# Re-timing of the expert-weight range scans within the attention schedule

A Trainium2 kernel in raw Bass, reviewed for correctness before it was run.

## The reference

~~~python
import numpy as np
import jax
import jax.numpy as jnp
def _softmax(x, axis=-1):
    return jax.nn.softmax(x, axis=axis)
def _gelu(x):
    return jax.nn.gelu(x, approximate=True)
def _silu(x):
    return jax.nn.silu(x)
def _sigmoid(x):
    return jax.nn.sigmoid(x)
def _layernorm(x, axis=-1, eps=1e-05):
    m = jnp.mean(x, axis=axis, keepdims=True)
    v = jnp.var(x, axis=axis, keepdims=True)
    return (x - m) / jnp.sqrt(v + eps)
def _scatter_add(tgt, idx, src, axis=0):
    return tgt.at[idx].add(src)
def _segment_sum(src, seg, n):
    return jax.ops.segment_sum(src, seg, n)
kernel_name = 'mk_flamingo_gated_d1_seqx_r4_ee61b5'
def setup_inputs(seed: int=0):
    np.random.seed(seed)
    _w = jnp.asarray
    def _rec_inputs():
        import jax
        import jax.numpy as jnp
        _rk = jax.random.key(seed)
        x = -0.0002928 + 1 * jax.random.normal(jax.random.fold_in(_rk, 1), (4, 512, 256), jnp.float32)
        _lenS = 512 - jax.random.randint(jax.random.fold_in(_rk, 7), (4,), 0, max(1, 512 // 4) + 1, jnp.int32)
        _lenS2 = 512 - jax.random.randint(jax.random.fold_in(_rk, 8), (4,), 0, max(1, 512 // 4) + 1, jnp.int32)
        _ctx_1024P = jax.random.normal(jax.random.fold_in(_rk, 11), (4, 16, 256), jnp.float32)
        _ctx_1024c = jax.random.dirichlet(jax.random.fold_in(_rk, 511), 0.3 * jnp.ones((16,), jnp.float32), (4, 512))
        _ctx_1024t = jnp.einsum('bsk,bkd->bsd', _ctx_1024c, _ctx_1024P)
        _ctx_1024t = _ctx_1024t * jax.lax.rsqrt(jnp.mean(jnp.square(_ctx_1024t)) + 1e-12) * 0.953939
        ctx_1024 = -1.39393e-06 + 0.999914 * (_ctx_1024t + 0.3 * jax.random.normal(jax.random.fold_in(_rk, 611), (4, 512, 256), jnp.float32))
        _g = jax.random.normal(jax.random.fold_in(_rk, 9001), (2, 1), jnp.float32)
        _g = jnp.sign(_g) * jnp.maximum(jnp.abs(_g), 1.0) + (_g == 0) * 1.0
        g_xattn = _g[0]
        g_ffn = _g[1]
        return (x, ctx_1024, g_xattn, g_ffn)
    x, ctx_1024, g_xattn, g_ffn = _rec_inputs()
    def _L0_xattn_setup():
        import jax, jax.numpy as jnp
        import numpy as np
        B, T, N_EMBD, N_HEAD = (2, 512, 256, 16)
        HEAD = N_EMBD // N_HEAD
        WINDOW = 64
        key = jax.random.key(seed)
        kq, kk, kv, kw = jax.random.split(key, 4)
        q = jax.random.normal(kq, (B, T, N_EMBD), dtype=jnp.float32)
        k = jax.random.normal(kk, (B, T, N_EMBD), dtype=jnp.float32)
        v = jax.random.normal(kv, (B, T, N_EMBD), dtype=jnp.float32)
        W_proj = jax.random.normal(kw, (N_EMBD, N_EMBD), dtype=jnp.float32) * (1.0 / np.sqrt(N_EMBD))
        b_proj = jnp.zeros((N_EMBD,), dtype=jnp.float32)
        return {'q': q, 'k': k, 'v': v, 'W_proj': W_proj, 'b_proj': b_proj}
    _L0_xattn_all = _L0_xattn_setup()
    _L0_xattn_in = {k: v for k, v in _L0_xattn_all.items() if k in ('W_proj', 'b_proj')}
    del _L0_xattn_all
    def _L0_ffn_setup():
        import jax, jax.numpy as jnp
        import numpy as np
        B, T, D, I, E, K = (2, 512, 256, 512, 8, 2)
        key = jax.random.key(seed)
        ks = jax.random.split(key, 5)
        s_d = 1.0 / np.sqrt(D)
        s_i = 1.0 / np.sqrt(I)
        return {'x': jax.random.normal(ks[0], (B, T, D), dtype=jnp.float32), 'Wg': jax.random.normal(ks[1], (E, D), dtype=jnp.float32) * s_d, 'W1': jax.random.normal(ks[2], (E, I, D), dtype=jnp.float32) * s_d, 'W2': jax.random.normal(ks[3], (E, I, D), dtype=jnp.float32) * s_d, 'W3': jax.random.normal(ks[4], (E, D, I), dtype=jnp.float32) * s_i}
    _L0_ffn_all = _L0_ffn_setup()
    _L0_ffn_in = {k: v for k, v in _L0_ffn_all.items() if k in ('Wg', 'W1', 'W2', 'W3')}
    del _L0_ffn_all
    return {'x': x, 'ctx_1024': ctx_1024, 'g_xattn': g_xattn, 'g_ffn': g_ffn, 'L0_xattn_W_proj': _L0_xattn_in['W_proj'], 'L0_xattn_b_proj': _L0_xattn_in['b_proj'], 'L0_ffn_Wg': _L0_ffn_in['Wg'], 'L0_ffn_W1': _L0_ffn_in['W1'], 'L0_ffn_W2': _L0_ffn_in['W2'], 'L0_ffn_W3': _L0_ffn_in['W3']}
def reference(x, ctx_1024, g_xattn, g_ffn, L0_xattn_W_proj, L0_xattn_b_proj, L0_ffn_Wg, L0_ffn_W1, L0_ffn_W2, L0_ffn_W3):
    import jax
    import jax.numpy as jnp
    def _L0_xattn_ref(q, k, v, W_proj, b_proj):
        import jax, jax.numpy as jnp
        import numpy as np
        B, T, N_EMBD, N_HEAD = (2, 512, 256, 16)
        HEAD = N_EMBD // N_HEAD
        WINDOW = 64
        Bsz, Tlen, _ = q.shape
        qh = q.reshape(Bsz, Tlen, N_HEAD, HEAD).transpose(0, 2, 1, 3)
        kh = k.reshape(Bsz, Tlen, N_HEAD, HEAD).transpose(0, 2, 1, 3)
        vh = v.reshape(Bsz, Tlen, N_HEAD, HEAD).transpose(0, 2, 1, 3)
        scale = 1.0 / np.sqrt(HEAD)
        scores = jnp.einsum('bhqd,bhkd->bhqk', qh, kh) * scale
        idx = jnp.arange(Tlen)
        dist = jnp.abs(idx[None, :] - idx[:, None])
        scores = jnp.where(dist[None, None] > WINDOW, -jnp.inf, scores)
        attn = jax.nn.softmax(scores, axis=-1)
        y = jnp.einsum('bhqk,bhkd->bhqd', attn, vh)
        y = y.transpose(0, 2, 1, 3).reshape(Bsz, Tlen, N_EMBD)
        return y @ W_proj.T + b_proj
    def _L0_ffn_ref(x, Wg, W1, W2, W3):
        import jax, jax.numpy as jnp
        import numpy as np
        B, T, D, I, E, K = (2, 512, 256, 512, 8, 2)
        scores = jnp.einsum('btd,ed->bte', x, Wg)
        topk_scores, topk_idx = jax.lax.top_k(scores, K)
        topk_probs = jax.nn.softmax(topk_scores, axis=-1)
        h1 = jnp.einsum('btd,eid->btei', x, W1)
        h2 = jnp.einsum('btd,eid->btei', x, W2)
        h = jax.nn.silu(h1) * h2
        expert_out = jnp.einsum('btei,edi->bted', h, W3)
        gating = jnp.sum(jax.nn.one_hot(topk_idx, E, dtype=x.dtype) * topk_probs[..., None], axis=-2)
        return jnp.einsum('bte,bted->btd', gating, expert_out)
    x = x + jnp.tanh(g_xattn[0]) * _L0_xattn_ref(_layernorm(x, axis=-1), ctx_1024, ctx_1024, L0_xattn_W_proj, L0_xattn_b_proj)
    x = x + jnp.tanh(g_ffn[0]) * _L0_ffn_ref(_layernorm(x, axis=-1), L0_ffn_Wg, L0_ffn_W1, L0_ffn_W2, L0_ffn_W3)
    return x
_drawn_inputs = setup_inputs
def setup_inputs(seed=0):
    import zlib
    import numpy as np
    out = dict(_drawn_inputs(seed))
    spreads = {'L0_xattn_b_proj': (0.0, 0.1)}
    factors = {}
    for name, (base, spread) in spreads.items():
        noise = np.random.default_rng([zlib.crc32(name.encode()), seed]).standard_normal(out[name].shape)
        drawn = base * np.exp(spread * noise) if base else spread * noise
        out[name] = jnp.asarray(drawn.astype(out[name].dtype))
    for name, factor in factors.items():
        out[name] = (out[name] * factor).astype(out[name].dtype)
    return out
~~~

## The kernel before

This version passed the check below.

Parts that the change does not touch are left out, as marked.

~~~python
from contextlib import ExitStack
import numpy as np
import concourse.bass as bass
from concourse import mybir
F32 = mybir.dt.float32
BF16 = mybir.dt.bfloat16
F16 = mybir.dt.float16
U32 = mybir.dt.uint32
I32 = mybir.dt.int32
ALU = mybir.AluOpType
ACT = mybir.ActivationFunctionType
AX = mybir.AxisListType
P = 128
B, T, D = 4, 512, 256
H, HD, WINDOW = 16, 16, 64
E, FI, TOPK = 8, 512, 2
NTOK = B * T
TPB = T // P
NT = NTOK // P
DB, FB = D // P, FI // P
EPS = 1e-5
Q_SCALE = 1.0 / HD ** 0.5
QUAD = 32
BAND = QUAD + 2 * WINDOW
PARTS = 6 * HD
ROWS = PARTS + 3
GROUP = 4
NG = H // GROUP
SLOTS_OF = (((0, 1, 2), (3, 5), (4,)), ((2, 3, 4), (1, 5), (0,)))
NEG = -1e30
REGION = NTOK + P
NTILES = NTOK * TOPK // P + E - 1
SPARE = E - 1
ROW = D + 2
CHUNK = DB * FI
NCHUNKS = 3 * E
STAGES = (0, 1, 2, 0, 1, 2, 0, 1, 3, 4, 5, 6, 2, 0, 1, 3)
def stage_of(i):
    n = i - E
    before = [m for m in range(n) if STAGES[m] == STAGES[n]]
    return STAGES[n], len(before) + 1, before[-1] + E if before else (E - 1 if STAGES[n] == 2 else None)
X_SCALE = 2.0 ** 11
SPLIT_ORDER = ([(0, e) for e in range(E)] + [(w, e) for w in (1, 2) for e in range(E // 2)] +
               [(w, e) for w in (1, 2) for e in range(E // 2, E)])
SLOTS = TOPK * NTOK
C_ID, C_MS, C_MT = 0, P, P + 3 * BAND
C_UP = C_MT + 2 * P
C_ONE = C_UP + P
NCB = C_ONE + P
C_IOTA, C_REG = NCB, NCB + E
C_TILE = C_REG + E
C_DEST = C_TILE + NTILES
C_P = C_DEST + NT
NCF = C_P + 1
SHEADS = [(0, 3), (3, 3), (6, 3), (9, 3), (12, 2), (14, 2)]
NS = len(SHEADS)
P_BUFS = 3
PAIR = 2
def constants():
    c = np.zeros((P, NCF), np.float32)
    p = np.arange(P)
    c[:, C_ID:C_ID + P] = np.eye(P)
    for kind in range(3):
        ms = c[:, C_MS + kind * BAND:C_MS + (kind + 1) * BAND]
        col = np.arange(BAND)[None, :]
        q = (p % QUAD)[:, None]
        ms[(col < q) | (col > q + 2 * WINDOW)] = NEG
        key = (p // QUAD * QUAD)[:, None] - WINDOW + col
        if kind == 0:
            ms[key < 0] = NEG
        if kind == 2:
            ms[key >= P] = NEG
    col = np.arange(2 * P)[None, :]
    mt = c[:, C_MT:C_MT + 2 * P]
    mt[(col < p[:, None]) | (col > p[:, None] + 2 * WINDOW)] = NEG
    c[:, C_UP:C_UP + P] = p[:, None] < p[None, :]
    c[:, C_ONE:C_ONE + P] = 1.0
    c[:, C_IOTA:C_IOTA + E] = np.arange(E)
    c[:, C_REG:C_REG + E] = np.arange(E) * REGION
    c[:, C_TILE:C_TILE + NTILES] = np.arange(NTILES)
    c[:, C_DEST:C_DEST + NT] = TOPK * (np.arange(NT)[None, :] * P + p[:, None])
    c[:, C_P] = p
    pad = np.zeros((E + SPARE, P, ROW), np.float32)
    pad[:, :, D] = SLOTS + np.arange(E + SPARE)[:, None] * P + p[None, :]
    return c, pad
SCAN_UNIT = (6, 7, 8, 9, 10, 11, 12, 13)
PREPARE = {2: ["ln1"], 3: ["xn"], 4: ["qturn"], 13: ["kpart1"], 14: ["ksplit", "qpart1"], 15: ["qsplit"]}
def prepare(b, names):
    made = {"kpart1": ("part1", b, 0), "ksplit": ("split", b, 0), "qpart1": ("part1", b, 1), "qsplit": ("split", b, 1)}
    return [made.get(name, (name, b)) for name in names]
def schedule():
    steps = [("ln1", 0), ("part1", 0, 0), ("split", 0, 0), ("stack", 0, 0), ("xn", 0), ("vcopy", 0), ("qturn", 0),
             ("part1", 0, 1), ("split", 0, 1), ("stack", 0, 1), ("ln1", 1), ("xn", 1)]
    between = {2: [("part1", 1, 0)], 6: [("split", 1, 0), ("stack", 1, 0), ("vcopy", 1)],
               10: [("qturn", 1), ("part1", 1, 1)], 13: [("split", 1, 1), ("stack", 1, 1)]}
    for u in range(NS * TPB):
        steps += [("smax", 0, u)] + between.get(u, [])
    steps += [("mrow", 0), ("mturn", 0)]
    splits = 0
    for b in range(B):
        first, last = (1, 12) if b == 0 else (5, 13)
        taken = 0
        for v in range(4 * NG):
            due = taken
            if b + 1 < B and first <= v:
                due = min(NS * TPB, -(-NS * TPB * (v + 1 - first) // (last - first)))
            banks = [("smax", b + 1, u) for u in range(taken, due)]
            taken = due
            steps.append(("score", b, v, 0))
            if b == B - 1 and splits:
                steps.append(("wlow", splits - 1))
            steps += banks[0:1]
            steps.append(("score", b, v, 1))
            steps += banks[1:2]
            if v >= 1:
                steps.append(("pv", b, v - 1))
                if v % 4 == 0:
                    steps.append(("yout", b, v // 4 - 1))
                if v % 4 == 1 and v > 1:
                    steps.append(("yturn", b, v // 4 - 1))
                    steps.append(("ynorm", b, v // 4 - 1))
            elif b > 0:
                steps.append(("pv", b - 1, 4 * NG - 1))
                steps.append(("yout", b - 1, NG - 1))
            steps += banks[2:]
            if b > 0:
                steps += post(b - 1, v)
            if 2 <= b + 1 < B and v == 0:
                steps += [("stack", b + 1, 0), ("stack", b + 1, 1), ("vcopy", b + 1)]
            if b + 1 < B and v == last - 1:
                steps.append(("mrow", b + 1))
            if b + 1 < B and v == last:
                steps.append(("mturn", b + 1))
            if b < B - 1:
                steps += [("wscan", E * b + e) for e in range(E) if SCAN_UNIT[e] == v]
                if b == B - 2:
                    steps += {14: [("wpower",)]}.get(v, [])
            else:
                steps += {0: [("wturn",)], 1: [("wcast",)]}.get(v, [])
                if v >= 2:
                    steps.append(("whigh", splits))
                    splits += 1
            if b + 2 < B:
                steps += prepare(b + 2, PREPARE.get(v, []))
    steps.append(("pv", B - 1, 4 * NG - 1))
    steps.append(("yout", B - 1, NG - 1))
    b = B - 1
    highs, lows = iter(range(splits, NCHUNKS)), iter(range(splits - 1, NCHUNKS))
    last = [("yturn", b, NG - 1), "high", ("ynorm", b, NG - 1), ("pturn", b, 0), ("pturn", b, 1), "high", "low", "low",
            ("proj", b, 0), "high", "low", ("proj", b, 1), ("ln2", b), "high", "low", ("xn2", b), "high", ("gturn", b, 0),
            ("gturn", b, 1), "high", "low", ("gate", b, 0), ("gate", b, 1), ("top2", b, 0), ("rank", b, 0),
            ("gates", b, 0), "high", "low", ("top2", b, 1), ("rank", b, 1), ("gates", b, 1), ("send", b, 0),
            ("send", b, 1), ("table",)]
    for step in last:
        steps.append(("whigh", next(highs)) if step == "high" else ("wlow", next(lows)) if step == "low" else step)
    steps += [("whigh", i) for i in highs] + [("wlow", i) for i in lows]
    return steps
def routed(b, part):
    if b == B - 1:
        return TPB // 2 * part, TPB // 2 * (part + 1), b + part
    return 0, TPB, b
def post(b, v):
    steps = [[], [("yturn", b, NG - 1), ("ynorm", b, NG - 1)], [("pturn", b, 0)], [("proj", b, 0), ("pturn", b, 1)],
             [("proj", b, 1)], [("ln2", b)], [("xn2", b)], [("gturn", b, 0)], [("gate", b, 0)], [("gturn", b, 1)],
             [("gate", b, 1)], [("top2", b, 0)], [("rank", b, 0), ("gates", b, 0), ("send", b, 0)]]
    return steps[v] if v < len(steps) else []
def build(nc, x, ctx_in, ctx_t, g_xattn, g_ffn, wp, bp, wg, w1, w2, w3, cst, pad, ones, out, xs, yt):
    steps = schedule()
    pm_use = {}
    for step in steps:
        if step[0] in ("wturn", "wcast", "mturn", "yturn", "pturn", "proj", "gturn", "gate", "rank"):
            pm_use[step] = len(pm_use) + 1
    with ExitStack() as stack:
        def sb(name, shape, dt=F32):
            return stack.enter_context(nc.sbuf_tensor(name, shape, dt))
        def bank(name, n=1):
            return stack.enter_context(nc.psum_tensor(name, [P, 512 * n], F32))
        def sem(name):
            return stack.enter_context(nc.semaphore(name))
        CF, CB = sb("CF", [P, NCF]), sb("CB", [P, NCB], BF16)
        X = sb("X", [P, NT, D])
        C = sb("C", [P, 2, TPB, D])
        VA = sb("VA", [P, 2, TPB, H, 2 * HD])
        XN = sb("XN", [P, TPB, DB, HD, H // DB])
        PART = sb("PART", [P, 2, 3, DB, T], BF16)
        RES = sb("RES", [P, DB, T])
        QS = sb("QS", [P, 2, H, T], BF16)
        KS = sb("KS", [P, 2, H, T], BF16)
        PR = sb("PR", [P, P_BUFS, GROUP, 2 * P])
        W1S = sb("W1S", [P, 1 + E, CHUNK])
        CT = W1S[:, 0, :].rearrange("p (b t) -> p b t", b=DB)
        WRAW = W1S[:, 1:1 + E, :]
        WP, WG, BT = sb("WP", [P, DB, D]), sb("WG", [P, DB, E]), sb("BT", [P, D])
        YS = sb("YS", [P, T])
        YN = sb("YN", [P, TPB, D])
        YR = sb("YR", [P, TPB, GROUP])
        TS = sb("TS", [P, 2, DB, P])
        XR = sb("XR", [P, TPB, TOPK, ROW])
        XRH = [XR[:, :, k, 0:D].bitcast(F16) for k in range(TOPK)]
        XN2 = XN[:, :, :, :, :].rearrange("p t b c h -> p t (b c h)")
        ST1, MV = sb("ST1", [P, TPB, 6]), sb("MV", [P, B, TPB, 2])
        ST2, MV2 = sb("ST2", [P, TPB, 6]), sb("MV2", [P, TPB, 2])
        VE, RS, HALF = sb("VE", [P, 2, TPB]), sb("RS", [P, B, TPB]), sb("HALF", [P, TPB])
        VE2, RS2 = sb("VE2", [P, TPB]), sb("RS2", [P, TPB])
        GT = sb("GT", [P, 2])
        TG = sb("TG", [P, 2])
        MX, MR = sb("MX", [P, 2, TPB, H]), sb("MR", [P, TPB, H])
        MS = sb("MS", [P, TPB, 3, H], BF16)
        MT = sb("MT", [3 * H, 2, T], BF16)
        SC = sb("SC", [P, TPB, E])
        M8, I8 = sb("M8", [P, TPB, 8]), sb("I8", [P, TPB, 8], U32)
        IDF = sb("IDF", [P, TPB, TOPK])
        OH = sb("OH", [P, TOPK, TPB, E])
        PICK = sb("PICK", [P, TPB, E])
        AB, AC = sb("AB", [P, TPB, E], BF16), sb("AC", [P, TPB + 1, E], BF16)
        DF = sb("DF", [P, TPB])
        EX = sb("EX", [P, TPB])
        G2 = sb("G2", [P, TPB, TOPK])
        SLOT, HIT = sb("SLOT", [P, TPB, E]), sb("HIT", [P, TPB, E])
        POSF, POS = sb("POSF", [P, TPB, TOPK]), sb("POS", [P, TPB, TOPK], U32)
        MXW, MW = sb("MXW", [P, 3, E]), sb("MW", [P, 3])
        WE = sb("WE", [P, 3], I32)
        EM, DG = sb("EM", [3, 1]), sb("DG", [3, 3])
        WE2 = sb("WE2", [P, 3])
        UP = sb("UP", [P, 3], I32)
        DOWN = sb("DOWN", [P, 3])
        IDH = sb("IDH", [P, P], F16)
        PPOS = sb("PPOS", [1, E], I32)
        CNT, TIL, END = sb("CNT", [P, E]), sb("TIL", [P, E], I32), sb("END", [P, E])
        TILF, ONE8 = sb("TILF", [P, E]), sb("ONE8", [P, E])
        PAST, BEF = sb("PAST", [1, NTILES, E]), sb("BEF", [1, NTILES, E])
        TE, TB, TR = sb("TE", [1, NTILES]), sb("TB", [1, NTILES]), sb("TR", [1, NTILES])
        TX = sb("TX", [1, 2, NTILES], I32)
        DI = sb("DI", [P, 4], U32)
        WF = [W1S[:, :, :].rearrange("p e i -> p (e i)").bitcast(F16),
              KS[:, :, :, :].rearrange("p a h t -> p (a h t)").bitcast(F16),
              QS[:, :, :, :].rearrange("p a h t -> p (a h t)").bitcast(F16)]
        arena = VA[:, :, :, :, :].rearrange("p a t h c -> p (a t h c)")
        STAGE = [C[:, 0, :, :].rearrange("p t d -> p (t d)"), C[:, 1, :, :].rearrange("p t d -> p (t d)"),
                 W1S[:, E, :]] + [arena[:, CHUNK * i:CHUNK * (i + 1)] for i in range(4)]
        SIL = arena[:, 0:2 * FI].rearrange("p (n i) -> p n i", n=2)
        HS = arena[:, 2 * FI:4 * FI].rearrange("p (n i) -> p n i", n=2)
        HH = arena[:, 4 * FI:6 * FI].bitcast(F16).rearrange("p (n s i) -> p n s i", n=2, s=2)
        HT = arena[:, 6 * FI:8 * FI].bitcast(F16).rearrange("p (n s b t) -> p n s b t", n=2, s=2, b=FB)
        arena2 = PR[:, :, :, :].rearrange("p a h t -> p (a h t)")
        XI = arena2[:, 0:4 * ROW].rearrange("p (n r) -> p n r", n=4)
        YO = arena2[:, 4 * ROW:4 * ROW + 4 * D].rearrange("p (n d) -> p n d", n=4)
        XT = arena2[:, 4 * ROW + 4 * D:4 * ROW + 6 * D].bitcast(F16).rearrange("p (n s b t) -> p n s b t", n=2, s=2, b=DB)
        PAD = PART[:, :, :, :, :].rearrange("p s n b t -> p (s n b t)").bitcast(F32)[:, 0:E * ROW].rearrange(
            "p (e r) -> p e r", e=E)
        YC = W1S[:, 0:NT * TOPK * D // CHUNK, :].rearrange("p e i -> p (e i)").rearrange("p (t k d) -> p t k d", t=NT, k=TOPK)
        PT = [bank("PT0"), bank("PT1")]
        PS = [bank("PS0"), bank("PS1")]
        PK = [bank("PK0"), bank("PK1")]
        PY = bank("PY")
        PM = bank("PM")
        tail = {("pturn", B - 1, 0): PT[0], ("pturn", B - 1, 1): PT[1], ("proj", B - 1, 0): PS[0],
                ("proj", B - 1, 1): PS[1], ("gturn", B - 1, 0): PK[0], ("gturn", B - 1, 1): PK[1],
                ("gate", B - 1, 0): PM, ("gate", B - 1, 1): PY,
                ("rank", B - 1, 0): PT[0], ("rank", B - 1, 1): PT[1]}
        tail_ts = [TS, RES[:, :, :].rearrange("p b t -> p (b t)")[:, 0:2 * D].rearrange(
            "p (t b q) -> p t b q", t=2, b=DB)]
        def bank_of(step):
            return tail.get(step, PM)
        def ts_of(step):
            return tail_ts[step[2]] if step in tail else TS
        P1, P2 = [PT[0], PS[0]], [PT[1], PS[1]]
        PHT, PXT, PYO = PK, PM, PY
        const_in = sem("const_in")
        x_in = [sem(f"x_in{b}") for b in range(B)]
        ctx_in_ready = [sem(f"ctx_in{b}") for b in range(B)]
        small_in, pad_in, spare_out = (sem(n) for n in (
            "small_in", "pad_in", "spare_out"))
        ones_in, w_in, cb_ready = sem("ones_in"), sem("w_in"), sem("cb_ready")
        setup_done, tanh_done, bias_done = sem("setup_done"), sem("tanh_done"), sem("bias_done")
        pool_step, dve_step, act_step = sem("pool_step"), sem("dve_step"), sem("act_step")
        var_ready, rstd_ready, var2_ready, rstd2_ready = (sem(n) for n in (
            "var_ready", "rstd_ready", "var2_ready", "rstd2_ready"))
        ct_in = [sem(f"ct_in{b}") for b in range(B)]
        xn_ready, q_turned, v_ready, x_biased = sem("xn_ready"), sem("q_turned"), sem("v_ready"), sem("x_biased")
        part1_ready = [sem("k_part1_ready"), sem("q_part1_ready")]
        parts_ready = [sem("k_parts_ready"), sem("q_parts_ready")]
        stack_in = [sem("k_stack_in"), sem("q_stack_in")]
        s_ready, max_taken = sem("s_ready"), sem("max_taken")
        mrow_ready = sem("mrow_ready")
        mrow_in = [sem("mrow_in0"), sem("mrow_in1")]
# ... lines 287 to 1110 left out
_OUT = (B, T, D)
def kernel(**inputs):
# ... lines 1113 to 1138 left out
    args = {k: nc.dram_tensor(k, v.shape, mybir.dt.from_np(v.dtype), kind="ExternalInput").ap()
            for k, v in arrays.items()}
    out = nc.dram_tensor("out", (NTOK, D), F32, kind="ExternalOutput").ap()
    xs = nc.dram_tensor("xs", (E * REGION + SPARE * P, ROW), F32, kind="Internal").ap()
    yt = nc.dram_tensor("yt", (SLOTS + (E + SPARE) * P, D), F32, kind="Internal").ap()
# ... lines 1144 to 1147 left out
~~~

## The change

The kernel splits the expert weights into scaled fp16 halves, so it first scans all 24 weight chunks for their largest magnitude, eight chunks in each of the first three batches. The change keeps the first five scans of a batch in units 6 to 10. It moves the last three out of units 11 to 13, where the previous batch's top-2 selection, ranking, gates and send are placed. They now run in units 14 and 15, where less post-attention work is scheduled.

~~~diff
--- before.py
+++ after.py
@@ -82,9 +82,9 @@
     c[:, C_P] = p
     pad = np.zeros((E + SPARE, P, ROW), np.float32)
     pad[:, :, D] = SLOTS + np.arange(E + SPARE)[:, None] * P + p[None, :]
     return c, pad
-SCAN_UNIT = (6, 7, 8, 9, 10, 11, 12, 13)
+SCAN_UNIT = (6, 7, 8, 9, 10, 14, 15, 15)
 PREPARE = {2: ["ln1"], 3: ["xn"], 4: ["qturn"], 13: ["kpart1"], 14: ["ksplit", "qpart1"], 15: ["qsplit"]}
 def prepare(b, names):
     made = {"kpart1": ("part1", b, 0), "ksplit": ("split", b, 0), "qpart1": ("part1", b, 1), "qsplit": ("split", b, 1)}
     return [made.get(name, (name, b)) for name in names]
~~~

## The check

The check is the build for the chip, then a run in the instruction-level simulator with its race detector on. The run must end, and the outputs must be finite and agree with the reference within bounds. The ways it can end:

A. it passes
B. a data race: two accesses to the same memory (SBUF, PSUM or DRAM) that nothing orders, a PSUM bank conflict among them
C. a semaphore race: a wait that different increments can meet, or an increment or clear that is not ordered with a wait and can change what the wait sees
D. deadlock or hang: instructions wait on each other for ever, whether the build finds the cycle, the simulator stops, or the run times out
E. NaN or inf turns up in an output or on the way
F. wrong values: finite, but they differ from the reference by more than the check allows
G. a read of memory that was never written or still holds another tile's data, or an access out of bounds
H. the build refuses the kernel: no space, an operand or instruction that the hardware rules do not allow, or a check of the builder such as low-precision accumulation
I. the chip stops the program with an error

## The review, before the run

Only `SCAN_UNIT` changes, so the risk lies in step order and in whatever consumes the scans.

**Counts.** `range(4 * NG)` gives units 0 to 15, so no entry falls outside the loop. Each `e` still occurs once per batch for `b < B - 1`, giving 3 × 8 = 24 = `NCHUNKS` scans. The numbering `E * b + e` stays increasing. Nothing is lost or duplicated.

**PM numbering.** `pm_use` lists neither `wscan` nor `wpower`, so PSUM turn-taking is unchanged. The banks and the `tail` map are untouched.

**Split phase.** `whigh` still starts at batch 3, unit 2, and `stage_of` does not read `SCAN_UNIT`. The last scan, in batch 2 unit 15, still precedes every step that overwrites `W1S`. That side looks safe in step order.

**Chunk reuse.** `WRAW` has eight slots for 24 scanned chunks, so slots are apparently refilled between batches. Slots 5, 6 and 7 are now released at units 14, 15 and 15. The next batch wants them at its units 14 and 15, still a whole batch later. If the refill follows its scan in step order, this costs time only.

**Scan to power.** This place deserves the least trust. `wpower` is pinned separately by `steps += {14: [("wpower",)]}.get(v, [])` in batch `B - 2` = 2. Before the change, that batch scanned chunks 16 to 23 in units 6 to 13, so all 24 scans preceded it. Now the order is:

- units 6 to 10: scans 16 to 20;
- unit 14: scan 21, then `wpower`;
- unit 15: scans 22 and 23.

`wpower` therefore stands after 22 scans, not 24. The buffers `MXW` `[P, 3, E]` and `MW` `[P, 3]` indicate that it folds eight per-chunk maxima into one per matrix. Two of the 24 columns have no producer yet.

The bodies are in the omitted lines, so the outcome turns on how `wpower` is ordered after the scans:

1. If scans and `wpower` share one in-order engine and `wpower` waits for the full scan count, it needs 24 while only 22 increments precede it. The remaining two scans sit behind that wait in the same stream. Then `wturn`, `wcast` and every split wait for ever. A completion count for scans is natural here, because slot refills need one too.
2. If `wpower` waits only on a running same-engine counter such as `dve_step`, it proceeds and reads two unwritten columns per partition. The simulator holds NaN there. That is E or G, depending on what reports it.
3. If the scans run on another engine that does not depend on the blocked one during units 14 and 15, a wait for 24 is met late and the kernel passes.
4. If the unwritten columns were somehow ignored, the scale would come from six of eight chunks, possibly with the same power of two.

Same-engine ordering does not rescue case 2. The Trainium skill's VectorE page says a same-engine read after write still needs a semaphore, so an explicit wait on the scans is expected. The file's per-stage semaphores (`xn_ready`, `part1_ready`, `max_taken`) make a cumulative stage count more likely than a running counter. That favours case 1.

**Numerics, shapes, space.** No operand, dtype, shape or allocation changes, so the build rules see the same instructions in another order.

A safe form of this change would also move `wpower` after the scans of unit 15.

Chances: A 12%, B 3%, C 4%, D 44%, E 18%, G 14%, F 3%, H 1%, I 1%.

Forecast: D.

## The result

The version deadlocked.

~~~text
DeadlockException: Deadlock detected!
simulate(): machine quiescent with 21 timeline(s) still parked — deadlock:
  core 0 I-1117: parked on SemWait { wait: SyncWait { sync_type: semaphore, id: 144, ant_name: Some("k_ready"), wait_mode: sem_ge_imm, wait_value: Some(99), wait_reg: None }, receive_overhead_ns: 8 }
  core 0 I-1119: parked on DeviceAcquire { device: Engine { engine: Activation, component: WAIT_STAGE }, role: OTHER, parts: DeviceParts { mask: 65535, mode: 0 } }
  core 0 I-1121: parked on DeviceAcquire { device: Engine { engine: Activation, component: WAIT_STAGE }, role: OTHER, parts: DeviceParts { mask: 65535, mode: 0 } }
  core 0 I-1995: parked on SemWait { wait: SyncWait { sync_type: semaphore, id: 173, ant_name: Some("w_scanned"), wait_mode: sem_ge_imm, wait_value: Some(24), wait_reg: None }, receive_overhead_ns: 7 }
  core 0 I-1997: parked on DeviceAcquire { device: Engine { engine: DVE, component: WAIT_STAGE }, role: OTHER, parts: DeviceParts { mask: 65535, mode: 0 } }
  core 0 I-1999: parked on DeviceAcquire { device: Engine { engine: DVE, component: WAIT_STAGE }, role: OTHER, parts: DeviceParts { mask: 65535, mode: 0 } }
  core 0 I-2001: parked on DeviceAcquire { device: Engine { engine: DVE, component: WAIT_STAGE }, role: OTHER, parts: DeviceParts { mask: 65535, mode: 0 } }
  core 0 I-2003: parked on DeviceAcquire { device: Engine { engine: DVE, component: WAIT_STAGE }, role: OTHER, parts: DeviceParts { mask: 65535, mode: 0 } }
  core 0 I-2005: parked on DeviceAcquire { device: Engine { engine: DVE, component: WAIT_STAGE }, role: OTHER, parts: DeviceParts { mask: 65535, mode: 0 } }
  core 0 I-2007: parked on DeviceAcquire { device: Engine { engine: DVE, component: WAIT_STAGE }, role: OTHER, parts: DeviceParts { mask: 65535, mode: 0 } }
  core 0 I-2009: parked on DeviceAcquire { device: Engine { engine: DVE, component: WAIT_STAGE }, role: OTHER, parts: DeviceParts { mask: 65535, mode: 0 } }
  core 0 I-2011: parked on DeviceAcquire { device: Engine { engine: DVE, component: WAIT_STAGE }, role: OTHER, parts: DeviceParts { mask: 65535, mode: 0 } }
  core 0 I-2018: parked on DeviceAcquire { device: Engine { engine: DVE, component: ISSUE_QUEUE }, role: OTHER, parts: DeviceParts { mask: 65535, mode: 0 } }
  core 0 I-210: parked on SemWait { wait: SyncWait { sync_type: semaphore, id: 178, ant_name: Some("w_low"), wait_mode: sem_ge_imm, wait_value: Some(8), wait_reg: None }, receive_overhead_ns: 0 }
  core 0 I-4745: parked on SemWait { wait: SyncWait { sync_type: semaphore, 
~~~

## The repair

A later version passed the same check. Against the failing version:

~~~diff
--- before.py
+++ after.py
@@ -77,19 +77,19 @@
     c[:, C_ONE:C_ONE + P] = 1.0
     c[:, C_IOTA:C_IOTA + E] = np.arange(E)
     c[:, C_REG:C_REG + E] = np.arange(E) * REGION
     c[:, C_TILE:C_TILE + NTILES] = np.arange(NTILES)
     c[:, C_DEST:C_DEST + NT] = TOPK * (np.arange(NT)[None, :] * P + p[:, None])
     c[:, C_P] = p
     pad = np.zeros((E + SPARE, P, ROW), np.float32)
     pad[:, :, D] = SLOTS + np.arange(E + SPARE)[:, None] * P + p[None, :]
     return c, pad
-SCAN_UNIT = (6, 7, 8, 9, 10, 14, 15, 15)
+SCAN_UNIT = (5, 6, 7, 8, 9, 10, 11, 12)
 PREPARE = {2: ["ln1"], 3: ["xn"], 4: ["qturn"], 13: ["kpart1"], 14: ["ksplit", "qpart1"], 15: ["qsplit"]}
 def prepare(b, names):
     made = {"kpart1": ("part1", b, 0), "ksplit": ("split", b, 0), "qpart1": ("part1", b, 1), "qsplit": ("split", b, 1)}
     return [made.get(name, (name, b)) for name in names]
 def schedule():
     steps = [("ln1", 0), ("part1", 0, 0), ("split", 0, 0), ("stack", 0, 0), ("xn", 0), ("vcopy", 0), ("qturn", 0),
              ("part1", 0, 1), ("split", 0, 1), ("stack", 0, 1), ("ln1", 1), ("xn", 1)]
     between = {2: [("part1", 1, 0)], 6: [("split", 1, 0), ("stack", 1, 0), ("vcopy", 1)],
                10: [("qturn", 1), ("part1", 1, 1)], 13: [("split", 1, 1), ("stack", 1, 1)]}
~~~

## Why

The fault lies in two entries of `SCAN_UNIT = (6, 7, 8, 9, 10, 14, 15, 15)`, taken together with a line the change left alone: `steps += {14: [("wpower",)]}.get(v, [])`. That line places `wpower` in unit 14 of batch `B - 2`, which is batch 2.

**Step order.** Scans are placed by `steps += [("wscan", E * b + e) for e in range(E) if SCAN_UNIT[e] == v]` for batches 0, 1 and 2.

- Batches 0 and 1 place 16 scans.
- Batch 2, units 6 to 10, places five more, which makes 21.
- Batch 2, unit 14, places scan 21, which makes 22. `wpower` follows in the same unit.
- Batch 2, unit 15, places scans 22 and 23, which makes 24.

The waiter, `wpower`, therefore comes first in code order. The two scans that would complete its count come after it.

**The message.** I-1995 is parked on `w_scanned` with `wait_value: Some(24)`. If each scan raises it once, as 24 for 24 scans suggests, the steps in front of `wpower` can supply 22 at most. The message does not print the semaphore's value, nor does it tie I-1995 to a step. By its name and the buffers `MXW` and `MW`, `wpower` is nevertheless the likely step, since it appears to need the maxima of all 24 chunks.

After I-1995, eight instructions from I-1997 to I-2011 are parked on the `DVE` `WAIT_STAGE`, and I-2018 on its `ISSUE_QUEUE`. This is the picture of a Vector queue stopped behind that wait. If scans 22 and 23 are issued on the same engine, they stand behind `wpower` in an in-order stream. `wpower` then waits for increments that only instructions behind it can give.

**Other parked lines.** I-210 waits for `w_low` to reach 8. The `wlow` steps come only in batch 3 and after, so they lie beyond the blockage. The 8 also fits `stage_of`, whose `E - 1` gives chunk 7 as the previous holder of stage 2. I-1117 waits for `k_ready` to reach 99, with two Activation instructions parked after it. It is probably a knock-on effect of the stopped Vector engine, but the lines that raise `k_ready` are left out.

**The repair.** It sets `SCAN_UNIT = (5, 6, 7, 8, 9, 10, 11, 12)`. The last scan of batch 2 now falls in unit 12, and all 24 precede `wpower` in unit 14. The two entries that were 15, now 11 and 12, remove the fault. The wait for 24 remains and can be met, so this is a cure and not a silenced check.

By step order the entry 14 was harmless, because in unit 14 the scan is appended before `wpower`. Moving the first five entries one unit earlier has nothing to do with the deadlock, since the version before had its scans in units 6 to 13 and passed. Neither of these was run separately.

A smaller alternative keeps the late scans and changes the key of `wpower` from 14 to 15. In that unit it would be appended after scans 22 and 23, and still before `wturn` in batch 3. Not run.

**Not settled.** The bodies of `wscan` and `wpower` are left out. That the scans run on the Vector engine is inferred. If they run on another engine, that engine was presumably stopped indirectly by the blocked one. Either way the count of 22 against 24 and the passing repair point to the same cause.

## On a chip

It would very probably hang there too: the wait for 24 is a real semaphore wait, and the Trainium skill's "Debugging Trainium Hangs" page lists unsatisfiable semaphore waits among the causes of kernel hangs. If the scans share the Vector queue, its strict first-in-first-out order, stated on the skill's TensorE page, keeps them behind the wait until the execute times out. No chip run is shown.

## The review in hindsight

The review was right in both cause and letter. The deciding step was to look for what consumes the scans instead of stopping at the 24 that are still issued. It found `wpower` pinned by its own key, listed the units, and concluded "`wpower` therefore stands after 22 scans, not 24." The wait on `w_scanned` for 24 shows the wait for the full scan count of its case 1; that the last scans sit behind it in the same stream fits the message but remains inferred.

One inference was weaker than it reads. On the way to case 1 the review cited the need for a semaphore on a same-engine read after write. A wait on a running counter such as `dve_step` is also a semaphore wait, and it could have been met at the point of `wpower`, so that rule does not separate case 1 from case 2. The argument from the file's per-stage semaphores carried the choice.

The suggested safe form, moving `wpower` after the unit 15 scans, is sound by step order but was not run. The repair moved the scans earlier instead.

## What to carry to other kernels

When a schedule table moves producers, find every consumer placed by a separate literal and recount how many producers precede it. A total that still adds up (24 scans here) says nothing about how many stand before the wait. If the consumer waits for the full count and a missing producer follows it in the same in-order stream, the kernel deadlocks. If the consumer stays put, the missing producers have to move in front of it, as in the repair, and the loads and buffers they use must be checked again at the new place.
